# A change to a kernel

A Trainium2 kernel in raw Bass. Each change is traced through the code before it is run; then its result is given, and at the end why.

## The inputs

From the reference program:

~~~python
kernel_name = 'mk_conv_preact_d2_conv_nhwc256_313a43'
~~~

The reference program's inputs, by name, type and shape:

~~~text
x: float32 [4, 128, 128, 256]
L0_conv_ln_g: float32 [256]
L0_conv_ln_b: float32 [256]
L0_conv_in_proj_w: float32 [1024, 256]
L0_conv_conv_w: float32 [512, 4]
L0_conv_conv_b: float32 [512]
L0_conv_x_proj_w: float32 [48, 512]
L0_conv_dt_proj_w: float32 [512, 16]
L0_conv_dt_proj_b: float32 [512]
L0_conv_A_log: float32 [512, 16]
L0_conv_D: float32 [512]
L0_conv_out_proj_w: float32 [256, 512]
L0_conv_proj_w: float32 [256, 256]
L0_conv_proj_b: float32 [256]
L0_conv_skip_scale: float32 [1]
L1_conv_wg: float32 [3, 3, 256]
L1_conv_wg1: float32 [3, 3, 256]
L1_conv_g_gamma: float32 [256]
L1_conv_g_beta: float32 [256]
L1_conv_g_mean: float32 [256]
L1_conv_g_var: float32 [256]
L1_conv_g1_gamma: float32 [256]
L1_conv_g1_beta: float32 [256]
L1_conv_g1_mean: float32 [256]
L1_conv_g1_var: float32 [256]
L1_conv_out_gamma: float32 [256]
L1_conv_out_beta: float32 [256]
L1_conv_out_mean: float32 [256]
L1_conv_out_var: float32 [256]
~~~

## The kernel

This version passes the check below. Parts that the changes do not touch are left out, as marked.

~~~python
import math
import numpy as np
import concourse.bass as bass
from concourse import mybir
from contextlib import ExitStack
F32 = mybir.dt.float32
BF16 = mybir.dt.bfloat16
ALU = mybir.AluOpType
ACT = mybir.ActivationFunctionType
P = 128
T = 512
LEAD = 2
# ... lines 13 to 16 left out
        self.sem, self.per = sem, per
    def of(self, t, k):
        return t * self.per + (LEAD * self.per + k)
def token_mixer(nc, a, debug=False):
    x = a["x"]
    B, H, W, C = x.shape
    L = H * W
    NCH = L // T
# ... lines 25 to 28 left out
    N = a["A_log"].shape[1]
    R = a["dt_proj_wT"].shape[0]
    DT0 = 3 * 2 * N
# ... lines 32 to 34 left out
    assert T % P == 0 and KC == 2 and KD == 4 and N == 16 and NCH >= 4 and NCH % 2 == 0
    x_tok = x.rearrange("b h w c -> b (h w) c")
    ctx = ExitStack()
    with ctx:
        def sb(name, shape, dt=F32):
            return ctx.enter_context(nc.sbuf_tensor(name, shape, dt))
        def signal(name, per):
            s = Signal(ctx.enter_context(nc.semaphore(name)), per)
            signals.append(s)
            return s
# ... lines 45 to 53 left out
        select = sb("select", [DT0, N, P], BF16)
# ... lines 55 to 64 left out
        a_log = sb("a_log", [P, KD, N])
        decay = sb("decay", [P, KD, N])
# ... lines 67 to 71 left out
        zeros = sb("zeros", [P, KD * N])
# ... lines 73 to 75 left out
        loads = [(ident[:], a["ident"]), (avg_all[:], a["avg_all"]), (select[:].bitcast(mybir.dt.uint16), a["select"][:, 0:N, :]),
# ... lines 77 to 90 left out
        loads += [(xp_w[:, :, 2 * N * i:2 * N * (i + 1)], xp_T[:, :, R:R + 2 * N]) for i in range(3)]
# ... lines 92 to 114 left out
        ):
# ... lines 116 to 128 left out
            def _(dve):
                nc.vector.memset(zeros[:], 0.0)
                nc.vector.memset(minus_half[:], -0.5).then_inc(const_ready, 1)
                for b in range(B):
# ... lines 133 to 138 left out
                    done = b * steps_per_batch
                    dve.wait_ge(stat_tile_done, (b + 1) * NT)
                    if b:
                        dve.wait_ge(stat_averaged, 2 * b)
                    for g in range(GROUPS):
                        last = nc.vector.bn_aggr(stat_mv[:, :, g], stat_bn[:, g, :, :])
                    last.then_inc(stat_step, 1)
                    dve.wait_ge(stat_averaged, 2 * b + 1)
                    nc.vector.tensor_copy(stat_mean[:], stat_psum[:, 0, 0:GROUPS]).then_inc(stat_step, 1)
                    dve.wait_ge(stat_step, done + 2)
                    nc.vector.tensor_tensor(stat_diff[:], stat_mv[:, 0, :], stat_mean[:], ALU.subtract).then_inc(stat_step, 1)
                    dve.wait_ge(stat_step, done + 3)
                    nc.vector.tensor_tensor(stat_diff[:], stat_diff[:], stat_diff[:], ALU.mult).then_inc(stat_step, 1)
                    dve.wait_ge(stat_step, done + 4)
                    nc.vector.tensor_tensor(stat_diff[:], stat_diff[:], stat_mv[:, 1, :], ALU.add).then_inc(stat_step, 1)
                    dve.wait_ge(stat_averaged, 2 * b + 2)
                    if b:
                        dve.wait_ge(stat_pow, b)
                    nc.vector.tensor_scalar(stat_rstd[:], stat_psum[:, 1, 0:GROUPS], GN_EPS0, None, ALU.add).then_inc(stat_step, 1)
                    dve.wait_ge(stat_pow, b + 1)
                    nc.vector.tensor_copy(gn_scale[:, b, :], stat_rstd[:])
                    nc.vector.scalar_tensor_tensor(gn_shift[:, b, :], stat_mean[:], -1.0, stat_rstd[:],
                                                   ALU.mult, ALU.mult).then_inc(stat_step, 1)
            @block.tensor
            def _(pe):
                pe.wait_ge(loaded, 16 * len(loads))
                for b in range(B):
                    pe.wait_ge(stat_step, b * steps_per_batch + 1)
                    nc.tensor.matmul(stat_psum[:, 0, 0:GROUPS], avg_all[:], stat_mv[:, 0, :],
                                     start=True, stop=True).then_inc(stat_averaged, 1)
                    pe.wait_ge(stat_step, b * steps_per_batch + 5)
                    nc.tensor.matmul(stat_psum[:, 1, 0:GROUPS], avg_all[:], stat_diff[:],
                                     start=True, stop=True).then_inc(stat_averaged, 1)
            @block.gpsimd
            def _(pool):
                pool.wait_ge(const_ready, 1)
                for b in range(B):
                    pool.wait_ge(stat_step, b * steps_per_batch + 6)
                    nc.gpsimd.tensor_tensor(stat_rstd[:], stat_rstd[:], minus_half[:], ALU.pow).then_inc(stat_pow, 1)
            @block.scalar
            def _(act):
                act.wait_ge(loaded, 16 * len(loads))
                nc.scalar.activation(decay[:], a_log[:], ACT.Exp).then_inc(act_ready, 1)
                nc.scalar.activation(skip_ident[:], ident[:], ACT.Copy, scale=skip_s[:, 0:1])
                for m in range(KD):
                    for tap in range(TAPS):
                        nc.scalar.activation(conv_of[:, m, tap, :], ident[:], ACT.Copy, scale=conv_w[:, m, tap:tap + 1])
                act.wait_ge(act_ready, 1)
                nc.scalar.mul(decay[:], decay[:], -1.0)
        with ExitStack() as layer0:
            mixer_layer(nc, a, layer0, locals())
        ctx.close()
        if not debug:
            with ExitStack() as layer1:
                diffusion_layer(nc, a, layer1, ident, minus_half, x1_mv, B, H, W, C)
def mixer_layer(nc, a, ctx, env):
    (B, L, NCH, Q, KC, C, DI, KD, N, R, DT0, TAPS, HALO, x_tok, x1_dram) = (
        env[k] for k in "B L NCH Q KC C DI KD N R DT0 TAPS HALO x_tok x1_dram".split())
    (ident, select, in_w, xp_w, dt_w, out_w, proj_w, conv_of, conv_b, dt_b, skip_D, decay, ln_g, ln_b,
     proj_b, skip_ident, zeros, minus_half, gn_scale, gn_shift, x1_mv) = (
        env[k] for k in ("ident select in_w xp_w dt_w out_w proj_w conv_of conv_b dt_b skip_D decay ln_g ln_b "
                         "proj_b skip_ident zeros minus_half gn_scale gn_shift x1_mv").split())
    def sb(name, shape, dt=F32):
        return ctx.enter_context(nc.sbuf_tensor(name, shape, dt))
    def signal(name, per):
        return Signal(ctx.enter_context(nc.semaphore(name)), per)
    NG = B * NCH
    MH = KD // 2
# ... lines 207 to 212 stand in the diff
    held = sb("held", [P, 2])
    bn1 = sb("bn1", [P, Q, 6])
    mv1 = sb("mv1", [P, Q, 2])
    rstd1 = sb("rstd1", [P, Q])
    shift1 = sb("shift1", [P, 2, Q])
    xnT = sb("xnT", [P, 3, KC, T])
    xi = sb("xi", [P, KD, HALO + T])
    zs = sb("zs", [P, KD, T])
    xs = sb("xs", [P, 2, KD, T])
    delta = sb("delta", [P, 2, KD, T])
    du = sb("du", [P, 2, KD, T])
    xd = sb("xd", [P, T])
    bc_rest = sb("bc_rest", [DT0, T])
    bc_high = sb("bc_high", [DT0, T], BF16)
    bc_mid = bc_high
    bc3 = sb("bc3", [DT0, 2, T], BF16)
    b_first = sb("b_first", [P, N])
    decay_arg = sb("decay_arg", [P, KD, N])
    decay_first = sb("decay_first", [P, KD, N])
    du_first = sb("du_first", [P, KD, N])
    h_first = sb("h_first", [P, KD, N])
    carry = sb("carry", [P, KD, N])
    c_wide = sb("c_wide", [P, 2, CG, T])
    hh = sb("hh", [P, HH, MH, T])
    hc = sb("hc", [P, HC, MH, T])
    xr = sb("xr", [P, Q, C])
    z2 = sb("z2", [P, Q, C])
    bn2 = sb("bn2", [P, Q, 6])
    mv2 = sb("mv2", [P, Q, 2])
    rstd2 = sb("rstd2", [P, Q])
    shift2 = sb("shift2", [P, 2, Q])
    z2T = sb("z2T", [P, KC, T])
    x1 = sb("x1", [P, KC, T])
    x1_bn = sb("x1_bn", [P, 2 * NCH, 6])
    x1_batch = sb("x1_batch", [P, 2])
    dA_ps = ctx.enter_context(nc.psum_tensor("dA_ps", [P, 2, MH, T], F32))
    y_ps = ctx.enter_context(nc.psum_tensor("y_ps", [P, MH, T], F32))
    B_ps = ctx.enter_context(nc.psum_tensor("B_ps", [P, T], F32))
    G = ctx.enter_context(nc.psum_tensor("G", [P, T], F32))
    c_dram = nc.dram_tensor("c_dram", [2, N, T], F32, kind="Internal").ap()
    x_loaded = signal("x_loaded", 16)
    gn_scaled = signal("gn_scaled", 1)
    gn_done = signal("gn_done", 1)
    ln1_stats = signal("ln1_stats", 1)
    ln1_mv = signal("ln1_mv", 1)
    ln1_eps = signal("ln1_eps", 1)
    ln1_rstd = signal("ln1_rstd", 3)
    ln1_norm = signal("ln1_norm", 1)
    xn_T = signal("xn_T", KC)
    xn_evac = signal("xn_evac", KC)
    xi_mm = signal("xi_mm", KD)
    xi_evac = signal("xi_evac", KD)
    halo_moved = signal("halo_moved", 1)
    conv_mm = signal("conv_mm", KD)
    conv_evac = signal("conv_evac", KD)
    xs_done = signal("xs_done", 1)
    xdbl_mm = signal("xdbl_mm", 1)
    xd_copied = signal("xd_copied", 1)
    bc_split = signal("bc_split", 1)
    bc_rested = signal("bc_rested", 1)
    bc_middle = signal("bc_middle", 1)
    bc_ready = signal("bc_ready", 1)
    dtp_mm = signal("dtp_mm", KD)
    dtp_evac = signal("dtp_evac", KD)
    delta_done = signal("delta_done", 1)
    du_done = signal("du_done", 2)
    b0_mm = signal("b0_mm", 1)
    b0_evac = signal("b0_evac", 1)
    arg_done = signal("arg_done", 1)
    decay0_done = signal("decay0_done", 1)
    du0_done = signal("du0_done", 1)
    carried = signal("carried", 2)
    first_done = signal("first_done", 2)
    c_stored = signal("c_stored", 16)
    c_loaded = [ctx.enter_context(nc.semaphore(f"c_loaded{i}")) for i in range(2)]
    dA_ready = signal("dA_ready", NU)
    first_put = signal("first_put", NU)
    carry_saved = signal("carry_saved", NU)
    B_ready = signal("B_ready", NU)
# ... lines 292 to 297 stand in the diff
    z_raw = signal("z_raw", KD)
    zs_done = signal("zs_done", 1)
    yg_done = signal("yg_done", KD)
    outp_mm = signal("outp_mm", 2)
    z2_copied = signal("z2_copied", 2)
    ln2_stats = signal("ln2_stats", 1)
    ln2_mv = signal("ln2_mv", 1)
    ln2_eps = signal("ln2_eps", 1)
    ln2_rstd = signal("ln2_rstd", 3)
    ln2_norm = signal("ln2_norm", 1)
    z2_T = signal("z2_T", KC)
    z2_evac = signal("z2_evac", KC)
    xr_loaded = signal("xr_loaded", 16)
    x1_mm = signal("x1_mm", KC)
    x1_evac = signal("x1_evac", KC)
    x1_stats = signal("x1_stats", 1)
    x1_stored = signal("x1_stored", 16)
    x1_total = ctx.enter_context(nc.semaphore("x1_total"))
    eps_set = ctx.enter_context(nc.semaphore("eps_set"))
    zeroed = ctx.enter_context(nc.semaphore("zeroed"))
    block = ctx.enter_context(nc.Block())
    def wait(eng, sig, t, k):
        if t >= 0:
            eng.wait_ge(sig.sem, t * sig.per + k)
    def wait_unit(eng, sig, v):
        if v >= 0:
            eng.wait_ge(sig.sem, v + 1)
    def is_chunk(t):
        return 0 <= t < NG
    def first_of_batch(t):
        return t % NCH == 0
    def place(v):
        t, i = v // NU, v % NU
        h, n = i // N, i % N
        return t, i, h, n, slice(MH * h, MH * (h + 1))
    def slots():
# ... lines 334 to 339 stand in the diff
            wait(sp, gn_scaled, t - 1, 1)
            b, j = t // NCH, t % NCH
            sp.dma_start(xt[:], x_tok[b, j * T:(j + 1) * T, :].rearrange("(q p) c -> p q c", p=P)
                         ).then_inc(x_loaded.sem, 16)
        def load_residual(t):
            wait(sp, x1_mm, t - 1, KC)
            b, j = t // NCH, t % NCH
            sp.dma_start(xr[:], x_tok[b, j * T:(j + 1) * T, :].rearrange("(q p) c -> p q c", p=P)
                         ).then_inc(xr_loaded.sem, 16)
        def store_x1(t):
            wait(sp, x1_evac, t, KC)
            b, j = t // NCH, t % NCH
            sp.dma_start(x1_dram[b, :, :, j * T:(j + 1) * T].rearrange("k p t -> p k t"), x1[:]
                         ).then_inc(x1_stored.sem, 16)
        def store_C(t):
            wait(sp, xd_copied, t, 1)
            sp.dma_start(c_dram[t % 2], xd[N:2 * N, :]).then_inc(c_stored.sem, 16)
        def load_C(q):
            t, j = q // (NU // CG), q % (NU // CG)
            if j == 0:
                wait(sp, c_stored, t, 16)
            wait_unit(sp, hC_done, CG * (q - 1) - 1)
            n0 = CG * j % N
            sp.dma_start(c_wide[:, q % 2], c_dram[t % 2, n0:n0 + CG, :].partition_broadcast(P)
                         ).then_inc(c_loaded[q % 2], 16)
        for g, s, v in slots():
            if s % CG == 0 and 0 <= v // CG + 1 < NG * NU // CG:
                load_C(v // CG + 1)
            if s == 9 and is_chunk(g - 2):
                store_x1(g - 2)
            if s == 14 and is_chunk(g + 2):
                load_x(g + 2)
            if s == 16 and is_chunk(g - 1):
                load_residual(g - 1)
            if s == 22 and is_chunk(g + 1):
                store_C(g + 1)
        wait(sp, x1_stored, NG - 1, 16)
    @block.gpsimd
    def _(pool):
        tt = nc.gpsimd.tensor_tensor
        nc.gpsimd.memset(eps[:], LN_EPS).then_inc(eps_set, 1)
        pool.wait_ge(eps_set, 1)
        def rstd(t, mv, out, shift, got_mv, eps_added, done, normed):
            wait(pool, got_mv, t, 1)
            wait(pool, normed, t - 1, 1)
            tt(out[:], mv[:, :, 1], eps[:], ALU.add).then_inc(eps_added.sem, 1)
            wait(pool, eps_added, t, 1)
            tt(out[:], out[:], minus_half[:, 0:Q], ALU.pow).then_inc(done.sem, 1)
            wait(pool, done, t, 1)
            tt(shift[:, 0], mv[:, :, 0], out[:], ALU.mult).then_inc(done.sem, 1)
            wait(pool, done, t, 2)
            tt(shift[:, 1], zeros[:, 0:Q], shift[:, 0], ALU.subtract).then_inc(done.sem, 1)
        def split_rest(t):
            wait(pool, bc_split, t, 1)
            tt(bc_rest[:], xd[0:DT0, :], bc_high[:], ALU.subtract).then_inc(bc_rested.sem, 1)
        def split_low(t, v):
            wait(pool, bc_middle, t, 1)
            wait_unit(pool, hC_done, v - 1)
            tt(bc3[4 * N:6 * N, t % 2], bc_rest[4 * N:6 * N, :], bc_mid[4 * N:6 * N, :],
               ALU.subtract).then_inc(bc_ready.sem, 1)
            wait(pool, bc_ready, t, 1)
        def groups(tile):
            return tile[:].rearrange("p q (g c) -> p q g c", g=GROUPS)
        def per_group(tile, b):
            return tile[:, b:b + 1].unsqueeze(3).broadcast_to([P, Q, GROUPS, C // GROUPS])
        def group_scale(t):
            wait(pool, x_loaded, t, 16)
            wait(pool, xn_T, t - 1, KC)
            tt(groups(gy), groups(xt), per_group(gn_scale, t // NCH), ALU.mult).then_inc(gn_scaled.sem, 1)
        def group_shift(t):
            wait(pool, gn_scaled, t, 1)
            tt(groups(gy), groups(gy), per_group(gn_shift, t // NCH), ALU.add).then_inc(gn_done.sem, 1)
        def gate(t, m0, m1):
            wait(pool, zs_done, t, 1)
            for m in range(m0, m1):
                wait(pool, y_evac, t, m + 1)
                tt(xs[:, t % 2, m], xs[:, t % 2, m], zs[:, m], ALU.mult).then_inc(yg_done.sem, 1)
        def front_arg(t):
            wait(pool, delta_done, t, 1)
            wait(pool, decay0_done, t - 1, 1)
            tt(decay_arg[:], delta[:, t % 2, :, 0].unsqueeze(2).broadcast_to([P, KD, N]), decay[:], ALU.mult
               ).then_inc(arg_done.sem, 1)
        def front_du(t, i):
            half = slice(MH * i, MH * (i + 1))
            tt(du[:, t % 2, half], delta[:, t % 2, half], xs[:, t % 2, half], ALU.mult).then_inc(du_done.sem, 1)
        def first_states(t, h):
            half = slice(MH * h, MH * (h + 1))
            if h == 0:
                wait(pool, b0_evac, t, 1)
                wait(pool, du_done, t, 2)
                tt(du_first[:], du[:, t % 2, :, 0].unsqueeze(2).broadcast_to([P, KD, N]),
                   b_first[:].unsqueeze(1).broadcast_to([P, KD, N]), ALU.mult).then_inc(du0_done.sem, 1)
                wait(pool, decay0_done, t, 1)
            wait(pool, first_put, t - 1, N * (h + 1))
            wait(pool, carry_saved, t - 1, N * (h + 1))
            wait(pool, du0_done, t, 1)
            if first_of_batch(t):
                nc.gpsimd.tensor_copy(h_first[:, half], du_first[:, half]).then_inc(first_done.sem, 1)
                pool.sem_inc(carried.sem, 1)
            else:
                tt(h_first[:, half], decay_first[:, half], carry[:, half], ALU.mult).then_inc(carried.sem, 1)
                wait(pool, carried, t, h + 1)
                tt(h_first[:, half], h_first[:, half], du_first[:, half], ALU.add).then_inc(first_done.sem, 1)
        def make_hC(v):
# ... lines 444 to 452 stand in the diff
                first_states(g, 1)
            if s == 3 and is_chunk(u):
                gate(u, 0, MH)
            if s == 4 and is_chunk(u):
                gate(u, MH, KD)
            if s == 13 and is_chunk(u):
                rstd(u, mv2, rstd2, shift2, ln2_mv, ln2_eps, ln2_rstd, ln2_norm)
            if s == 20 and is_chunk(g + 2):
                group_scale(g + 2)
            if s == 21 and is_chunk(g + 2):
                group_shift(g + 2)
            if s == 22 and is_chunk(f):
                split_rest(f)
            if s == 24 and is_chunk(f):
                split_low(f, v)
            if s == 25 and is_chunk(g + 2):
                rstd(g + 2, mv1, rstd1, shift1, ln1_mv, ln1_eps, ln1_rstd, ln1_norm)
            if s == 26 and is_chunk(f):
                front_arg(f)
                front_du(f, 0)
            if s == 27 and is_chunk(f):
                front_du(f, 1)
            if s == 28 and is_chunk(f):
# ... lines 476 to 481 stand in the diff
        def make_dA(v):
            t, i, h, n, half = place(v)
            if i == 0:
                wait(act, delta_done, t, 1)
            wait_unit(act, scan_done, v - 2)
            for k in range(MH):
                m = MH * h + k
                last = nc.scalar.activation(dA_ps[:, v % 2, k, 1:T], delta[:, t % 2, m, 1:T], ACT.Exp,
                                            scale=decay[:, m, n:n + 1])
            last.then_inc(dA_ready.sem, 1)
        def save_carry(v):
            t, i, h, n, half = place(v)
            wait_unit(act, scan_done, v)
            if n == 0:
                wait(act, first_done, t, h + 1)
            nc.scalar.copy(carry[:, half, n], hh[:, v % HH, :, T - 1]).then_inc(carry_saved.sem, 1)
        def put_first(v):
            t, i, h, n, half = place(v)
            if n == 0:
                wait(act, first_done, t, h + 1)
            wait_unit(act, hC_done, v - HH)
            wait_unit(act, carry_saved, v - HH)
            nc.scalar.copy(hh[:, v % HH, :, 0], h_first[:, half, n]).then_inc(first_put.sem, 1)
        def front_xn(t, k):
            wait(act, xn_T, t, k + 1)
            nc.scalar.activation(xnT[:, t % 3, k], G[:], ACT.Identity, bias=ln_b[:, k:k + 1],
                                 scale=ln_g[:, k:k + 1]).then_inc(xn_evac.sem, 1)
        def front_halo(t):
            wait(act, conv_mm, t - 1, KD)
            wait(act, xi_evac, t - 1, KD)
            if first_of_batch(t):
                nc.scalar.copy(xi[:, :, 0:HALO], zeros[:, 0:KD * HALO].rearrange("p (k h) -> p k h", h=HALO)
                               ).then_inc(halo_moved.sem, 1)
            else:
                nc.scalar.copy(xi[:, :, 0:HALO], xi[:, :, T:T + HALO]).then_inc(halo_moved.sem, 1)
        def front_xi(t, m):
            if m == 0:
                wait(act, halo_moved, t, 1)
            wait(act, xi_mm, t, m + 1)
            nc.scalar.copy(xi[:, m, HALO:], G[:]).then_inc(xi_evac.sem, 1)
        def front_conv(t, m):
            wait(act, conv_mm, t, m + 1)
            wait(act, outp_mm, t - 2, 2)
            nc.scalar.activation(xs[:, t % 2, m], G[:], ACT.Identity, bias=conv_b[:, m:m + 1]).then_inc(conv_evac.sem, 1)
        def front_silu(t):
            wait(act, conv_evac, t, KD)
            flat = xs[:, t % 2].rearrange("p k t -> p (k t)")
            nc.scalar.activation(flat, flat, ACT.Silu).then_inc(xs_done.sem, 1)
        def front_xd(t):
            wait(act, xdbl_mm, t, 1)
            wait(act, dtp_mm, t - 1, KD)
            wait(act, b0_mm, t - 1, 1)
            wait(act, bc_ready, t - 1, 1)
            wait(act, c_stored, t - 1, 16)
            nc.scalar.copy(xd[0:DT0 + R, :], G[0:DT0 + R, :]).then_inc(xd_copied.sem, 1)
            wait(act, xd_copied, t, 1)
            wait_unit(act, B_ready, (t - 1) * NU - 1)
            nc.scalar.copy(bc3[0:2 * N, t % 2], xd[0:2 * N, :])
            nc.scalar.copy(bc_high[:], xd[0:DT0, :]).then_inc(bc_split.sem, 1)
        def front_mid(t):
            wait(act, bc_rested, t, 1)
            nc.scalar.copy(bc3[2 * N:4 * N, t % 2], bc_rest[2 * N:4 * N, :])
            nc.scalar.copy(bc_mid[:], bc_rest[:]).then_inc(bc_middle.sem, 1)
        def norm(t, tile, rstd, shift, got_rstd, done):
            wait(act, got_rstd, t, 3)
            for q in range(Q):
                last = nc.scalar.activation(tile[:, q, :], tile[:, q, :], ACT.Identity, bias=shift[:, 1, q:q + 1],
                                            scale=rstd[:, q:q + 1])
# ... lines 550 to 557 left out
        def front_b0(t):
            wait(act, b0_mm, t, 1)
            wait(act, du0_done, t - 1, 1)
            nc.scalar.copy(b_first[:], G[:, 0:N]).then_inc(b0_evac.sem, 1)
# ... lines 562 to 587 left out
        for g, s, v in slots():
            f, u, w = g + 1, g - 1, g - 2
            if is_chunk(g):
# ... lines 591 to 594 left out
                if v + 1 < NG * NU:
# ... lines 596 to 627 left out
            if is_chunk(g):
                if v:
                    save_carry(v - 1)
                if v + 2 < NG * NU:
                    put_first(v + 2)
            elif v == NG * NU:
# ... lines 634 to 647 left out
    def _(dve):
        tt, stt = nc.vector.tensor_tensor, nc.vector.scalar_tensor_tensor
        nc.vector.memset(dA_ps[:, :, :, 0:1], 0.0).then_inc(zeroed, 1)
        def make_dBu(v):
# ... lines 652 to 655 left out
            wait_unit(dve, hC_done, v - HH)
# ... lines 657 to 659 left out
        def scan(v):
# ... lines 661 to 663 left out
            states = hh[:, v % HH].rearrange("p k t -> p (k t)")
            nc.vector.tensor_tensor_scan(states, dA_ps[:, v % 2].rearrange("p k t -> p (k t)"), states, 0.0,
                                         ALU.mult, ALU.add).then_inc(scan_done.sem, 1)
        def hold():
            nc.vector.memset(held[:, 0:1], 0.0)
        def moments(t, src, bn, mv, stats, got_mv):
            for q in range(Q):
                last = nc.vector.bn_stats(bn[:, q, :], src(q))
            last.then_inc(stats.sem, 1)
            wait(dve, stats, t, 1)
            hold()
            for q in range(Q):
                last = nc.vector.bn_aggr(mv[:, q, :], bn[:, q, :])
            last.then_inc(got_mv.sem, 1)
        def front_moments(t):
            wait(dve, gn_done, t, 1)
            moments(t, lambda q: gy[:, q, :], bn1, mv1, ln1_stats, ln1_mv)
        def y_out(t, h):
            wait(dve, y_acc, t, N * (h + 1))
            for k in range(MH):
                m = MH * h + k
                stt(xs[:, t % 2, m], xs[:, t % 2, m], skip_D[:, m:m + 1], y_ps[:, k],
                    ALU.mult, ALU.add).then_inc(y_evac.sem, 1)
        def back_moments(t):
            wait(dve, z2_copied, t, 2)
            moments(t, lambda q: z2[:, q, :], bn2, mv2, ln2_stats, ln2_mv)
        def back_stats(t):
            b, j = t // NCH, t % NCH
            wait(dve, x1_evac, t, KC)
            for k in range(KC):
                last = nc.vector.bn_stats(x1_bn[:, 2 * j + k, :], x1[:, k])
            last.then_inc(x1_stats.sem, 1)
            if j == NCH - 1:
                wait(dve, x1_stats, t, 1)
                hold()
                nc.vector.bn_aggr(x1_batch[:], x1_bn[:].rearrange("p n s -> p (n s)")).then_inc(x1_total, 1)
                dve.wait_ge(x1_total, 2 * b + 1)
                nc.vector.tensor_copy(x1_mv[:, :, b:b + 1], x1_batch[:].unsqueeze(2)).then_inc(x1_total, 1)
                dve.wait_ge(x1_total, 2 * b + 2)
        for g, s, v in slots():
            f, u, w = g + 1, g - 1, g - 2
            if is_chunk(g):
                if v == 0:
                    make_dBu(0)
                if v + 1 < NG * NU:
                    make_dBu(v + 1)
                scan(v)
            if s == 2 and is_chunk(u):
                y_out(u, 1)
            if s == 8 and is_chunk(w):
                back_stats(w)
            if s == 12 and is_chunk(u):
                back_moments(u)
            if s == 18 and is_chunk(g):
                y_out(g, 0)
            if s == 23 and is_chunk(g + 2):
                front_moments(g + 2)
    @block.tensor
    def _(pe):
        def spread_B(v):
            t, i, h, n, half = place(v)
            if i == 0:
                wait(pe, bc_ready, t, 1)
            wait_unit(pe, dBu_done, v - 1)
            nc.tensor.matmul(B_ps[:], select[:, n, :], bc3[:, t % 2], start=True, stop=True).then_inc(B_ready.sem, 1)
        def add_y(v):
            t, i, h, n, half = place(v)
            if n == 0 and h:
# ... lines 732 to 741 stand in the diff
                wait(pe, z_raw, t - 2, KD)
                wait(pe, x1_evac, t - 3, 1)
                wait(pe, b0_evac, t - 1, 1)
            else:
                wait(pe, xn_evac, t, k)
            for q in range(Q):
                last = nc.tensor.transpose(G[:, q * P:(q + 1) * P], gy[:, q, k * P:(k + 1) * P], ident[:])
            last.then_inc(xn_T.sem, 1)
        def front_xi(t, m):
            if m == 0:
                wait(pe, xn_evac, t, KC)
            else:
                wait(pe, xi_evac, t, m)
            for k in range(KC):
                last = nc.tensor.matmul(G[:], in_w[:, k, m * P:(m + 1) * P], xnT[:, t % 3, k],
                                        start=(k == 0), stop=(k == KC - 1))
            last.then_inc(xi_mm.sem, 1)
        def front_conv(t, m, tap0, tap1):
            if tap0 == 0:
                if m == 0:
                    wait(pe, xi_evac, t, KD)
                    wait(pe, z2_copied, t - 2, 2)
                else:
                    wait(pe, conv_evac, t, m)
            for tap in range(tap0, tap1):
                last = nc.tensor.matmul(G[:], conv_of[:, m, tap, :], xi[:, m, tap:tap + T],
                                        start=(tap == 0), stop=(tap == TAPS - 1))
            if tap1 == TAPS:
                last.then_inc(conv_mm.sem, 1)
        def front_xdbl(t):
            wait(pe, xs_done, t, 1)
            wait(pe, z2_evac, t - 2, 1)
            for m in range(KD):
                last = nc.tensor.matmul(G[0:DT0 + R, :], xp_w[:, m, :], xs[:, t % 2, m], start=(m == 0), stop=(m == KD - 1))
            last.then_inc(xdbl_mm.sem, 1)
        def front_dt(t, m):
            if m == 0:
                wait(pe, xd_copied, t, 1)
            else:
                wait(pe, dtp_evac, t, m)
            nc.tensor.matmul(G[:], dt_w[DT0:DT0 + R, m * P:(m + 1) * P], xd[DT0:DT0 + R, :],
                             start=True, stop=True).then_inc(dtp_mm.sem, 1)
        def front_b0(t):
            wait(pe, dtp_evac, t, KD)
            nc.tensor.matmul(G[:, 0:N], xd[0:N, 0:1].broadcast_to([N, P]), ident[0:N, 0:N],
                             start=True, stop=True).then_inc(b0_mm.sem, 1)
        def gate_z(t, m):
            if m == 0:
                if is_chunk(t + 1):
                    wait(pe, b0_evac, t + 1, 1)
                wait(pe, x1_evac, t - 2, KC)
                if t >= 1:
                    wait(pe, x1_evac, t - 1, 1)
            else:
                wait(pe, z_raw, t, m)
            for k in range(KC):
                last = nc.tensor.matmul(G[:], in_w[:, k, (KD + m) * P:(KD + m + 1) * P], xnT[:, t % 3, k],
                                        start=(k == 0), stop=(k == KC - 1))
            last.then_inc(z_mm.sem, 1)
        def back_out(t, q):
            if q == 0:
                wait(pe, yg_done, t, KD)
                wait(pe, x1_evac, t - 1, KC)
                wait(pe, z_raw, t, KD)
                if is_chunk(t + 2):
                    wait(pe, xi_evac, t + 2, KD)
            if q == 2:
                wait(pe, z2_copied, t, 1)
# ... lines 810 to 812 left out
                                        start=(m == 0), stop=(m == KD - 1))
                for k in range(KC if m == 0 else 0):
                    nc.tensor.matmul(G[:, at + k * P:at + (k + 1) * P], xnT[:, t % 3, k, q * P:(q + 1) * P],
                                     skip_ident[:], start=False, stop=False, skip_group_check=True)
            if q % 2:
                last.then_inc(outp_mm.sem, 1)
        def back_T(t, k):
            if k == 0:
                wait(pe, ln2_norm, t, 1)
                if is_chunk(t + 2):
                    wait(pe, conv_evac, t + 2, KD)
            else:
                wait(pe, z2_evac, t, k)
                if is_chunk(t + 2):
                    wait(pe, b0_evac, t + 2, 1)
            for q in range(Q):
                last = nc.tensor.transpose(G[:, q * P:(q + 1) * P], z2[:, q, k * P:(k + 1) * P], ident[:])
            last.then_inc(z2_T.sem, 1)
        def back_proj(t, k):
            if k == 0:
                wait(pe, z2_evac, t, KC)
                wait(pe, xr_loaded, t, 16)
            else:
                wait(pe, x1_evac, t, k)
                if is_chunk(t + 1):
                    wait(pe, z_raw, t + 1, KD)
                if is_chunk(t + 3):
                    wait(pe, xi_evac, t + 3, KD)
            for c in range(KC):
                last = nc.tensor.matmul(G[:], proj_w[:, c, bass.ds(k, P, KC)], z2T[:, c],
                                        start=(c == 0), stop=(c == KC - 1))
                for q in range(Q if c == 0 else 0):
                    nc.tensor.matmul(G[:, q * P:(q + 1) * P], xr[:, q, bass.ds(k, P, KC)], ident[:],
                                     start=False, stop=False, skip_group_check=True)
            last.then_inc(x1_mm.sem, 1)
        def stage(g, s):
            f, u, w = g + 1, g - 1, g - 2
            if is_chunk(f):
                if s < 2:
                    front_T(f, s)
                elif s < 6:
                    front_xi(f, s - 2)
                elif 11 <= s < 19:
                    tap = (s - 11) % 2 * 2
                    front_conv(f, (s - 11) // 2, tap, tap + 2)
                elif s == 20:
                    front_xdbl(f)
                elif 21 <= s < 25:
                    front_dt(f, s - 21)
                elif s == 25:
                    front_b0(f)
            if is_chunk(w) and s == 6:
                back_proj(w, 1)
            if is_chunk(u):
                if 7 <= s < 11:
                    back_out(u, s - 7)
                elif s == 19:
                    back_T(u, 0)
                elif s == 26:
                    back_T(u, 1)
                elif s == 27:
                    back_proj(u, 0)
            if is_chunk(g) and s >= 28:
                gate_z(g, s - 28)
        for g, s, v in slots():
            if v == 0:
                spread_B(0)
# ... lines 880 to 892 stand in the diff
def diffusion_layer(nc, a, ctx, ident, minus_half, x1_mv, B, H, W, C):
    KC = C // P
    NR = H // ROWS
    M = ROWS * W
    assert W == P and M == T and KC == 2 and NR % 2 == 0 and NR >= 6
    x1_dram = a["x1_dram"]
    x1_rows = x1_dram.rearrange("b k p (h w) -> b p k h w", w=W)
    out_tok = a["out"].rearrange("b h w c -> b (h w) c")
    def sb(name, shape, dt=F32):
        return ctx.enter_context(nc.sbuf_tensor(name, shape, dt))
    signals = []
    def signal(name, per):
        s = Signal(ctx.enter_context(nc.semaphore(name)), per)
        signals.append(s)
        return s
    def wait(eng, sig, t, k):
        eng.wait_ge(sig.sem, sig.of(t, k))
    avg4 = sb("avg4", [P, P])
    up_one = sb("up_one", [P, P])
    down_one = sb("down_one", [P, P])
    taps_w = sb("taps_w", [P, 2, 9, KC])
    taps = sb("taps", [P, 2, KC, 9, P])
    bn_in = sb("bn_in", [P, 3, 4, KC])
    bn_s = sb("bn_s", [P, 3, KC])
    bn_b = sb("bn_b", [P, 3, KC])
    g2_mean = sb("g2_mean", [P, B])
    g2_var = sb("g2_var", [P, B])
    g2_scale = sb("g2_scale", [P, B])
    g2_shift = sb("g2_shift", [P, B])
    neg_one = sb("neg_one", [P, P])
    neg_down = sb("neg_down", [P, P])
    swirl_of = sb("swirl_of", [P, KC, P])
    den_bias = sb("den_bias", [P, 1])
    root_bias = sb("root_bias", [P, 1])
    g2_now = sb("g2_now", [P, 2])
    with (
        nc.psum_tensor("g2_psum", [P, 2, 512], F32) as g2_psum,
        nc.semaphore("c_loaded") as c_loaded,
        nc.semaphore("c_step") as c_step,
        nc.semaphore("c_mean") as c_mean,
        nc.semaphore("c_pow") as c_pow,
        nc.Block() as block,
    ):
        @block.sync
        def _(sp):
            for dst, src in ((avg4, "avg4"), (up_one, "up_one"), (down_one, "down_one"), (taps_w, "taps_w"), (bn_in, "bn_in")):
                sp.dma_start(dst[:], a[src]).then_inc(c_loaded, 16)
        @block.vector
        def _(dve):
            nc.vector.memset(den_bias[:], -4 * DT * DT)
            nc.vector.memset(root_bias[:], math.log(ROOT))
            dve.wait_ge(c_loaded, 16 * 5)
            nc.vector.tensor_scalar(neg_one[:], ident[:], -1.0, None, ALU.mult)
            nc.vector.tensor_scalar(neg_down[:], down_one[:], -1.0, None, ALU.mult)
            nc.vector.tensor_tensor(swirl_of[:, 0], ident[:], down_one[:], ALU.subtract)
            nc.vector.tensor_tensor(swirl_of[:, 1], up_one[:], ident[:], ALU.subtract)
            for c in range(2):
                for k in range(KC):
                    for i in range(9):
                        nc.vector.tensor_scalar(taps[:, c, k, i, :], ident[:], taps_w[:, c, i, k:k + 1], None, ALU.mult)
            nc.vector.tensor_scalar(bn_s[:], bn_in[:, :, 3, :], BN_EPS, None, ALU.add).then_inc(c_step, 1)
            dve.wait_ge(c_pow, 1)
            nc.vector.tensor_tensor(bn_s[:], bn_s[:], bn_in[:, :, 0, :], ALU.mult).then_inc(c_step, 1)
            dve.wait_ge(c_step, 2)
            nc.vector.tensor_tensor(bn_b[:], bn_in[:, :, 2, :], bn_s[:], ALU.mult).then_inc(c_step, 1)
            dve.wait_ge(c_step, 3)
            nc.vector.tensor_tensor(bn_b[:], bn_in[:, :, 1, :], bn_b[:], ALU.subtract).then_inc(c_step, 1)
# ... lines 960 to 969 left out
            nc.vector.tensor_tensor(g2_var[:], g2_var[:], x1_mv[:, 1, :], ALU.add).then_inc(c_step, 1)
            dve.wait_ge(c_mean, 2)
            nc.vector.tensor_scalar(g2_scale[:], g2_psum[:, 1, 0:B], GN_EPS1, None, ALU.add).then_inc(c_step, 1)
# ... lines 973 to 1064 left out
    def batch(eng, prep, period, finish):
        for b in range(B):
            u0 = b * NR
            prep(b, 0, u0, 0)
            period(b, 0, u0, 0, finishes=False, prepares=True, ahead=True)
            for i in range(NR // 2 - 2):
                period(b, i * 2 + 1, u0 + i * 2 + 1, 1, finishes=True, prepares=True, ahead=True)
                period(b, i * 2 + 2, u0 + i * 2 + 2, 0, finishes=True, prepares=True, ahead=True)
            period(b, NR - 3, u0 + NR - 3, 1, finishes=True, prepares=True, ahead=True, last_load=True)
            period(b, NR - 2, u0 + NR - 2, 0, finishes=True, prepares=True, ahead=False, bottom=True)
            period(b, NR - 1, u0 + NR - 1, 1, finishes=True, prepares=False, ahead=False)
            finish(b, NR - 1, u0 + NR - 1)
    @block.sync
    def _(sp):
# ... lines 1079 to 1103 left out
        def period(b, r, u, par, finishes, prepares, ahead, bottom=False, last_load=False):
            if finishes:
                finish(b, r - 1, u - 1)
            if ahead:
# ... lines 1108 to 1111 left out
    def _(act):
# ... lines 1113 to 1206 left out
        def period(b, r, u, par, finishes, prepares, ahead, bottom=False, last_load=False):
# ... lines 1208 to 1215 left out
            if prepares:
# ... lines 1217 to 1219 left out
                if ahead:
# ... lines 1221 to 1224 left out
    def _(pool):
        tt = nc.gpsimd.tensor_tensor
        def rows(u):
# ... lines 1228 to 1230 left out
            tt(row_two[:].rearrange(cells), sn[:, :, 0:ROWS + 1].rearrange(cells),
               sn[:, :, 1:ROWS + 2].rearrange(cells), ALU.add).then_inc(rows_done.sem, 1)
# ... lines 1233 to 1235 left out
            tt(row_sum[:].rearrange(cells), row_two[:, :, 0:ROWS].rearrange(cells),
               row_two[:, :, 1:ROWS + 1].rearrange(cells), ALU.add).then_inc(rows_done.sem, 1)
        def channel_factors(u, par):
# ... lines 1239 to 1245 left out
            tt(same[:, 0], chan[:, 1], sqy[:, 1], ALU.add).then_inc(chan_done.sem, 1)
            wait(pool, chan_done, u, 3)
            tt(chan[:, 1], chan[:, 1], sqy[:, 1], ALU.subtract).then_inc(chan_done.sem, 1)
            tt(chan[:, 0], chan[:, 0], sqy[:, 0], ALU.add).then_inc(chan_done.sem, 1)
        def side_factors(u, par):
# ... lines 1251 to 1255 left out
            tt(flat(c_left[:, par]), flat(c_right[:, par]), flat(sqx[:]), ALU.add).then_inc(side_done.sem, 1)
# ... lines 1257 to 1264 left out
        def add_source(u, par, i):
            wait(pool, old_done, u, i + 1)
            wait(pool, src_done, u, 2)
            tt(flat(q_old[:]), flat(q_old[:]), flat(src[:, par]), ALU.add).then_inc(old_sourced.sem, 1)
        def add_residual(u):
            wait(pool, fo_done, u, 1)
            wait(pool, xres_loaded, u, 16)
            tt(flat(fo[:]), flat(fo[:]), flat(xres[:]), ALU.add).then_inc(added.sem, 1)
# ... lines 1273 to 1279 left out
        def period(b, r, u, par, finishes, prepares, ahead, bottom=False, last_load=False):
# ... lines 1281 to 1294 left out
    def _(dve):
        tt, stt = nc.vector.tensor_tensor, nc.vector.scalar_tensor_tensor
        def twice(t):
            return flat(t).unsqueeze(1).broadcast_to([P, 2, KC * M])
        def products(u, par, it):
# ... lines 1300 to 1321 left out
            if it in OLD_STEPS:
                i = OLD_STEPS.index(it)
# ... lines 1324 to 1329 left out
        def add_up(u, it):
# ... lines 1331 to 1333 left out
            tt(new, new, flat(q_mid[:, OWN]), ALU.add).then_inc(sums.sem, 1)
            wait(dve, sums, u, 2 * it + 1)
            wait(dve, side_products, u, it + 1)
            tt(new, new, flat(q_right[:]), ALU.add).then_inc(sums.sem, 1)
            wait(dve, sums, u, 2 * it + 2)
            tt(new, new, flat(q_left[:]), ALU.subtract).then_inc(h_done.sem, 1)
        def sobel(u):
# ... lines 1341 to 1345 left out
            stt(sqy[:].rearrange(cells), shifted(row_dif, 1), 2.0, shifted(row_dif, 0), ALU.mult, ALU.add
# ... lines 1347 to 1350 left out
            tt(sqy[:].rearrange(cells), sqy[:].rearrange(cells), shifted(row_dif, 2), ALU.add).then_inc(sobel_done.sem, 1)
            tt(sqx[:].rearrange(cells), shifted(row_sum, 2), shifted(row_sum, 0), ALU.subtract
               ).then_inc(sobel_done.sem, 1)
        def denominator(u):
            wait(dve, den_x, u, 1)
            stt(flat(den[:]), flat(sqy[:]), 1.0 + 2 * DT, flat(den[:]), ALU.add, ALU.mult).then_inc(coef.sem, 1)
        def diffusivities(u):
            wait(dve, rec_done, u, 1)
            stt(flat(den[:]), flat(den[:]), -4 * DT * DT, flat(rec[:]), ALU.add, ALU.mult).then_inc(coef.sem, 1)
# ... lines 1360 to 1362 left out
            stt(flat(sqx[:]), flat(sqx[:]), 1.0, flat(rec[:]), ALU.add, ALU.mult).then_inc(coef.sem, 1)
            stt(flat(sqy[:]), flat(sqy[:]), 1.0, flat(rec[:]), ALU.add, ALU.mult).then_inc(coef.sem, 1)
            wait(dve, coef, u, 5)
            tt(flat(den[:]), flat(sqx[:]), flat(sqy[:]), ALU.add).then_inc(coef.sem, 1)
# ... lines 1367 to 1377 left out
        def period(b, r, u, par, finishes, prepares, ahead, bottom=False, last_load=False):
# ... lines 1379 to 1398 left out
    def _(pe):
        def add(out, weights, term, first, last):
# ... lines 1401 to 1403 left out
        def old_terms(u, par, it):
            new = state(it + 1)
            if it == 0:
                wait(pe, fo_done, u - 1, 1)
                wait(pe, src_done, u, 1)
                add(new, ident[:], src2, True, False)
            elif it == 1:
                wait(pe, side_products, u, 1)
                add(new, ident[:], src2, True, False)
            else:
                wait(pe, side_products, u, it)
                wait(pe, old_sourced, u, OLD_STEPS.index(it - 1) + 1)
                add(new, ident[:], q_old, True, False).then_inc(old_used.sem, 1)
# ... lines 1417 to 1474 left out
        def period(b, r, u, par, finishes, prepares, ahead, bottom=False, last_load=False):
# ... lines 1476 to 1503 left out
def constants():
    N = 16
    ident = np.eye(P, dtype=np.float32)
    avg_all = np.full((P, P), 1.0 / P, np.float32)
    select = np.zeros((6 * N, 2 * N, P), np.uint16)
    for part in range(3):
        for n in range(2 * N):
            select[2 * N * part + n, n, :] = 0x3F80
# ... lines 1512 to 1530 left out
def kernel(**inputs):
# ... lines 1532 to 1538 left out
    B, H, W, C = given["x"].shape
# ... lines 1540 to 1543 left out
~~~

## The check

Each version is built for the chip and then run in the instruction-level simulator with its race detector on. The run must end, and the outputs must be finite and agree with the reference within bounds. A version can fail by a data race, a semaphore race, a deadlock, NaN or inf, wrong values, a read of memory that it has not written, or a refusal by the build. The simulator fills memory that was never written with NaN and refuses most reads of bytes that still belong to an earlier tile.

## Change 1, to the kernel above

~~~diff
--- before.py
+++ after.py
@@ -207,6 +207,7 @@
     NU = 2 * N
     CG = 4
     HH, HC = 6, 4
+    PAIRED = (7, 9, 11, 15, 19, 29)
     xt = sb("xt", [P, Q, C])
     gy = sb("gy", [P, Q, C])
     eps = sb("eps", [P, Q])
@@ -292,6 +293,7 @@
     dBu_done = signal("dBu_done", NU)
     scan_done = signal("scan_done", NU)
     hC_done = signal("hC_done", NU)
+    pair_summed = signal("pair_summed", len(PAIRED))
     y_acc = signal("y_acc", NU)
     y_evac = signal("y_evac", KD)
     z_mm = signal("z_mm", KD)
@@ -334,6 +336,11 @@
         for g in range(-2, NG + 2):
             for s in range(NU):
                 yield g, s, g * NU + s
+    def joins_next(v):
+        return v % NU + 1 in PAIRED
+    def wait_pair(eng, v):
+        t, s = v // NU, v % NU
+        eng.wait_ge(pair_summed.sem, t * len(PAIRED) + PAIRED.index(s) + 1)
     @block.sync
     def _(sp):
         def load_x(t):
@@ -444,9 +451,15 @@
             wait_unit(pool, scan_done, v)
             if v % CG == 0:
                 pool.wait_ge(c_loaded[v // CG % 2], 16 * (v // CG // 2 + 1))
-            wait_unit(pool, y_acc, v - HC)
+            if v >= HC and joins_next(v - HC):
+                wait_pair(pool, v - HC + 1)
+            else:
+                wait_unit(pool, y_acc, v - HC)
             tt(hc[:, v % HC], hh[:, v % HH],
                c_wide[:, v // CG % 2, v % CG].unsqueeze(1).broadcast_to([P, MH, T]), ALU.mult).then_inc(hC_done.sem, 1)
+        def sum_pair(v):
+            wait_unit(pool, hC_done, v)
+            tt(hc[:, v % HC], hc[:, v % HC], hc[:, (v - 1) % HC], ALU.add).then_inc(pair_summed.sem, 1)
         for g, s, v in slots():
             f, u = g + 1, g - 1
             if s == 2 and is_chunk(g):
@@ -476,6 +489,8 @@
                 first_states(f, 0)
             if is_chunk(g):
                 make_hC(v)
+                if s in PAIRED:
+                    sum_pair(v)
     @block.scalar
     def _(act):
         act.wait_ge(zeroed, 1)
@@ -732,10 +747,13 @@
                 wait(pe, y_evac, t, MH)
             elif n == 0:
                 wait(pe, y_evac, t - 1, KD)
-            wait_unit(pe, hC_done, v)
+            if i in PAIRED:
+                wait_pair(pe, v)
+            else:
+                wait_unit(pe, hC_done, v)
             for k in range(MH):
                 last = nc.tensor.matmul(y_ps[:, k], ident[:], hc[:, v % HC, k], start=(n == 0), stop=(n == N - 1))
-            last.then_inc(y_acc.sem, 1)
+            last.then_inc(y_acc.sem, 2 if i in PAIRED else 1)
         def front_T(t, k):
             if k == 0:
                 wait(pe, ln1_norm, t, 1)
@@ -880,13 +898,15 @@
                 spread_B(1)
             if is_chunk(g) and v + 2 < NG * NU:
                 spread_B(v + 2)
-            y = v - 3
-            turn = y >= 0 and y < NG * NU
-            if turn and y % N:
-                add_y(y)
+            ahead = [v - 3, v - 2] if s % N == 1 else [] if s % N == 2 else [v - 3]
+            turns = [y for y in ahead if 0 <= y < NG * NU and not joins_next(y)]
+            for y in turns:
+                if y % N:
+                    add_y(y)
             stage(g, s)
-            if turn and y % N == 0:
-                add_y(y)
+            for y in turns:
+                if y % N == 0:
+                    add_y(y)
 K_STEPS, DT, BN_EPS, GN_EPS1 = 5, 0.2, 1e-3, 1e-5
 ROWS = 4
 ROOT = math.sqrt(2 * DT)
~~~

### Trace

1. The hunks, in order.
 - H1 adds `PAIRED = (7, 9, 11, 15, 19, 29)`.
 - H2 adds the semaphore `pair_summed`, 6 per chunk.
 - H3 adds `joins_next` and `wait_pair`.
 - H4 changes the wait before the write of `hc[:, v % HC]` and adds `sum_pair`, an in-place add on Pool over `hc`.
 - H5 calls `sum_pair(v)` after `make_hC(v)`.
 - H6 makes `add_y` wait on `pair_summed` for paired units and raise `y_acc` by 2.
 - H7 changes the order in which PE issues `add_y` and drops the units that join the next one.

2. Names and resources. `place` gives i = v % 32, which equals s because `yield g, s, g * NU + s`. `NU`, `PAIRED` and `HC` are set before their first use, and `signal` takes `per` = 6. The printed names in the mixer scope come to 67 semaphores with the new one. The Trainium skill gives 256 per NeuronCore. Lines left out hide the outer count, but one more is small. No new tensor is allocated.

3. Which units are joined? `v % NU + 1 in PAIRED` gives i = 6, 8, 10, 14, 18, 28. Could a pair straddle the halves h=0 (i<16) and h=1? The pairs are 6/7, 8/9, 10/11, 14/15, 18/19 and 28/29, so none straddles. No unit is both the head of one pair and the tail of another. `start=(n == 0)` belongs to i=0 and i=16, neither skipped. `stop=(n == N - 1)` belongs to i=15 (a tail, still issued) and i=31. The accumulation over `y_ps` keeps its first and last matmul.

4. `sum_pair(7)`: `wait_unit(pool, hC_done, v)` asks for 8. Only `make_hC` on Pool raises that semaphore, once per unit, so 8 covers `hc[3]` (unit 7) and `hc[2]` (unit 6). The add reads `hc[3]` and `hc[2]` and writes `hc[3]`. All operands are SBUF, fp32, [128, 2, 512], which Pool may use. Output and first input are the same pattern, element for element. The read-after-write between Pool instructions has its semaphore wait.

5. Reuse of the head's slot. Slot 2 is rewritten by `make_hC(10)`, where v - HC = 6 and `joins_next(6)` is true, so it calls `wait_pair(pool, 7)`. That is `pair_summed` ≥ 0·6 + 0 + 1 = 1, which the sum at 7 provides. Nothing on PE reads slot 2 for unit 6, since unit 6 is skipped there. In chunk 1, v=42 gives `wait_pair(43 - 4)`, i.e. unit 39, s=7, value 7. After chunk 0 the count is 6, and 7 is exactly this sum. For v=32, v - HC = 28 is a head; `wait_pair(29)` asks for 6, the last sum of chunk 0, issued in slot 29. Pool has already issued each such sum, so it cannot block itself.

6. Reuse of the tail's slot. `make_hC(11)` has v - HC = 7, not a head since 8 is not in `PAIRED`. It waits `y_acc` ≥ 8. PE raises `y_acc` by 1 for units 0 to 5 (6), then by 2 at unit 7 (8), so 8 means unit 7's matmuls have finished reading. PE itself waited for the sum, which orders the in-place write before the rewrite. A plain unit, `make_hC(9)`, x=5: `y_acc` ≥ 6, after six single increments. x=12: units 0–5, 7(+2), 9(+2), 11(+2) give 12, then unit 12 gives 13 = x+1. The count keeps its old meaning at every unit that is waited for. Units 13 and 15 bring it to 14 and 16.

7. Is a partial `y_acc` value open to two increments? PE alone raises it, in issue order, and the skill's TensorE account says matmuls complete in program order. The values jumped over (7, 9, 11, 15, 19, 29) would be asked for only for the heads, and those go to `wait_pair`. `y_out` asks for 16 and 32 per chunk, both still reached exactly: 17 and 18 after units 16 and 17, 20 after 19, 28 after 27, 30 after 29, 32 after 31.

8. Is an increment of 2 legal on a matmul? The Trainium skill's constraint list says compute semaphores go by 1 and DMA semaphores by 16. It does not say that a build check rejects 2, and the builder takes the amount as an argument of `then_inc`. This stays an unproven risk of refusal.

9. PE order. Ordinary slot: `ahead` = [v-3]. s=1 (v=33): [30, 31]. s=2: empty, where 31 used to go. s=3 (v=35): unit 32, n=0, after the stage. s=17: [14, 15], and 14 is filtered as a head. s=18: empty. s=19: 16, after the stage. Every non-head unit is issued once and in increasing order. At the start, v=1 gives -2 and -1, filtered. At the end, v=NG·NU gives i=29 and v=NG·NU+1 gives 30 and 31, both inside the range of `slots()`.

10. Does moving unit 15 or 31 one slot earlier close a cycle? At s=17 PE waits for `pair_summed` of unit 15, i.e. Pool slot 15. Pool needs scan 15 and, for `make_hC(15)`, `y_acc` of unit 11, issued by PE at slot 14. The scan needs `dBu` 15, and its `B_ready` came from `spread_B(15)` in slot 13. `dBu` 15 also needs `hC_done` of 9, already available. `y_out(g, 0)` stands on DVE in slot 18, behind scan 18, so scan 15 is not behind it. At s=1 PE waits for hC of i=31, from Pool slot 31. Pool's work up to there (`first_states(f, 0)` at 28) needs `b0_evac`, fed by PE slot 25, and `front_du`, fed by PE slots 21 to 24. DVE's wait for 32 stands in slot 2, after PE slot 1. No edge points forward.

11. Could the steady ring of four `hc` slots stall? `make_hC(x+4)` waits for unit x, issued by PE at slot x+3 behind `spread_B(x+5)`, which needs `dBu_done` of x+4. DVE issues that in its slot x+3, ahead of scan x+3, with `hC_done` of x-2 required. None of these waits for hC of x+4. The pair sum at x+1 is only behind hC of x+1. The ring moves.

12. PSUM. `y_ps[:, k]` is 512 fp32, one 2 KiB bank each. Unit 16 waits `y_evac` at 2 and unit 0 of the next chunk waits for `KD` of the previous chunk. DVE reads only after 16 or 32, and no PE write to those banks is issued between. With unit 31 moved forward, unit 32 still waits for the evacuation.

13. Other users. `hh` and `c_wide` are freed through `hC_done`, whose increments are unchanged; the sum touches only `hc`. Values: h₆C₆ + h₇C₇ in fp32, then the identity matmul, is the same sum in another grouping. Some ACT lines are left out; a wait there on `y_acc` would still see a monotone count.

14. Weighing. No race, cycle or lost term follows from the printed lines. The riskiest new access is Pool's rewrite of the head's slot, closed by `wait_pair(pool, v - HC + 1)`. The residual doubt is the increment of 2 on a matmul. The forecast is that the version passes.

Verdict before the run: it passes the check (chance of passing: 85 in 100).

### Result

The version passed the check. It also gave the right result on a Trainium2 chip.

## Why change 1 passed

A near version failed with a data race:

~~~text
RaceCondition: Serialization hazard (Pool instruction with Q7 core 4 reading SBUF partitions 64-79 then Pool instruction with Q7 core 0 reading SBUF partitions 64-79): the earlier instruction is Pool instruction #63 and engine Pool is only synchronized with Pool instructions through #62 when the current instruction issues; two Q7 cores both reading, or both writing, the same 16 SBUF partitions at the same time can corrupt data and hang the Pool engine (seen on trn2 hardware). Make the Pool engine wait for the earlier instruction's completion before it issues the current one.
Earlier instruction:
[cut]
~~~

From that version to this one:

~~~diff
--- before.py
+++ after.py
@@ -208,5 +208,5 @@
     CG = 4
     HH, HC = 6, 4
-    PAIRED = (7, 9, 11, 15, 19, 23)
+    PAIRED = (7, 9, 11, 15, 19, 29)
     xt = sb("xt", [P, Q, C])
     gy = sb("gy", [P, Q, C])
~~~

The tight spot is `split_low`, called at `s == 24`. Its operands start at 4 * 16 = 64, as in `bc_rest[4 * N:6 * N, :]`, so its Q7 core 0 works on partitions 64-79. In a full-width Pool instruction those belong to core 4.

The message states this; the Trainium skill's GPSIMD page adds that consecutive Pool instructions are no barrier between cores.

What closes it is `wait_unit(pool, hC_done, v - 1)`. At v = 24 it asks for 24, the completion of `make_hC(23)`. With `PAIRED = (7, 9, 11, 15, 19, 29)` that is the last Pool instruction issued in slot 23. The sum of 19 was waited for earlier: `make_hC(22)` calls `wait_pair` on 19.

With 23 in the tuple, `if s in PAIRED:` puts `sum_pair(23)` behind `make_hC(23)`. It raises `pair_summed`, which `split_low` never waits for. The message's "only synchronized with Pool instructions through #62" fits: #62 is likely `make_hC(23)` and #63 `sum_pair(23)`, though the printed part names neither. Moving the last pair to 29 leaves only start-0 Pool work behind that sum until slot 24 of the next chunk, before which `make_hC(32)` has waited for it.

The trace in hindsight. The forecast was right. Steps 4 to 7 and 9 to 11 decided it: slot reuse, the `y_acc` count, the PE order and the absence of a cycle. Recomputed: `pair_summed` reaches 6 per chunk and unit 39 asks for 7; `y_acc` reads 8, 10, 12 after units 7, 9, 11 and 32 at the chunk's end; the mixer scope prints 67 semaphores.

The gap: no step set `sum_pair` beside `split_low`, the Pool neighbour starting at partition 64, so the near version's fault would have been missed. Step 8's doubt over an increment of 2 on a matmul is settled for this kernel, by the build and by the chip run. Step 13's remark on unprinted ACT lines rested on left-out code.

To carry over. When a Pool instruction is added after one whose semaphore a later Pool instruction waits on, check whether that later one starts at another partition; if so, its wait must cover the added instruction, not the one before it.
